# Two-layer graph network with neighbour means, edge features and normalised node rows

A Trainium2 kernel in raw Bass, and a series of changes to it. Each change is traced through the code, then its result is given.

The Sync queue loads the node rows into `x_sb` in five steps; the Vector engine takes their moments, the Activation engine normalises them, and the rows go to DRAM in `h_rows[0]`. For each group of edges Pool gathers source rows by the indices that the Activation engine wrote, the Vector engine builds one-hots of the destinations, PE multiplies, and the Vector engine adds the window into `sums`. Rounds interleave these groups with units that build `count` tables in layer 0, stored to DRAM and loaded back in layer 1, and with blocks of 256 nodes that go through the weights, a leaky slope and a store. A flag read by `general` selects this schedule or a plain looped one. Counting semaphores such as `s_used`, `s_added`, `s_idx`, `u_zero` and `n_store` order the engines, and buffers of the setup phase give their memory up to later ones.

## The inputs

The reference program's inputs, by name, type and shape:

~~~text
x: float32 [6250, 128]
src: int32 [100000]
dst: int32 [100000]
edge_attr_128: float32 [100000, 128]
L0_gnn_Wn0: float32 [128, 128]
L0_gnn_Ws0: float32 [128, 128]
L0_gnn_Wi0: float32 [128, 128]
L0_gnn_Wn1: float32 [128, 128]
L0_gnn_Ws1: float32 [128, 128]
L0_gnn_Wi1: float32 [128, 128]
~~~

## The kernel

This version passes the check below. Parts that the changes do not touch are left out, as marked.

~~~python
import concourse.bass as bass
from concourse import mybir
from contextlib import ExitStack
def gnn_program(nc, x, src, dst, edge_attr, Wn0, Ws0, Wi0, Wn1, Ws1, Wi1, out):
    fp32 = mybir.dt.float32
    bf16 = mybir.dt.bfloat16
    i32 = mybir.dt.int32
    i16 = mybir.dt.int16
    ALU = mybir.AluOpType
    ACT = mybir.ActivationFunctionType
    AX = mybir.AxisListType
    ds = bass.ds
    P = 128
    NODES, D = x.shape
    EDGES = src.shape[0]
    W = 144
    WU = 128
    BLOCK = 256
    BLOCKS = -(-NODES // BLOCK)
    COLS = BLOCKS * BLOCK
    WINDOWS = -(-COLS // W)
    TABLE = WINDOWS * W
    TAIL_N = NODES - (BLOCKS - 1) * BLOCK
    NB = 5
    STEPS = BLOCKS // NB
    TILES = 2 * BLOCKS
    UNITS = 16
    CHUNKS = 14
    UNIT = P * CHUNKS
    SPAN = 4
    ALL_CHUNKS = UNITS * CHUNKS
    HALF = ALL_CHUNKS // 2
    CW = 14
    CODES = TILES * CW
    COUNTED = UNITS * UNIT
    SLOTS = 16
    QUADS = 4
    QS = SLOTS // QUADS
    GROUP = P * SLOTS
    FULL = (EDGES - COUNTED) // GROUP
    GROUPS = FULL + 1
    TAIL_P = (EDGES - COUNTED - FULL * GROUP) // SLOTS
    ROUNDS = UNITS // 2
    GATHERED = (GROUPS, GROUPS - ROUNDS)
    POSITIONS = (0, 2, 3)
    BUILT0 = ALL_CHUNKS
    BUILT = ROUNDS * SLOTS
    assert BUILT == P
    SLOPE = (1.0 / 8.0 + 1.0 / 3.0) / 2.0
    EPS = 1e-5
    FIRST_B = 8
    LAG = 3
    AT_END = [BLOCKS - 2, BLOCKS - 1, ROUNDS - LAG, ROUNDS - LAG + 1, FIRST_B - 1]
    BATCHES = ((0, 2), (2, 5))
# ... lines 55 to 66 left out
    with ctx:
        def sb(name, shape, dt=fp32):
            return ctx.enter_context(nc.sbuf_tensor(name, shape, dt))
        def pb(name, shape):
            return ctx.enter_context(nc.psum_tensor(name, shape, fp32))
        def sem(name):
            return ctx.enter_context(nc.semaphore(name))
        h_dram = [nc.dram_tensor(f"h{layer}_rows", (COLS, D), fp32, kind="Internal").ap() for layer in range(2)]
        h_rows = [h.rearrange("(b p j) d -> p b (j d)", p=P, j=2) for h in h_dram]
        count_dram = nc.dram_tensor("count_units", (UNITS, P, TILES * WU), bf16, kind="Internal").ap()
# ... lines 77 to 117 left out
        in_u_edge = u_edge[:, 2:CHUNKS, :].rearrange("p k d -> p (k d)")
        def nth(buffer, i, count=1):
            return buffer[:, i * BLOCK:(i + count) * BLOCK]
        end_mean = [nth(in_hot, i) for i in range(5)]
        end_lone = [nth(in_hot, 5 + i) for i in range(3)] + [nth(in_u_hot, i) for i in range(2)]
        end_met = [nth(in_u_hot, 2 + i) for i in range(5)]
        end_made = [nth(in_u_edge, i) for i in range(5)]
        with ExitStack() as setup:
            def setup_sb(name, shape, dt=fp32):
                return setup.enter_context(nc.sbuf_tensor(name, shape, dt))
            setup_sb("first_part", [P, TILES, D], bf16)
            dst_i = setup_sb("dst_i", [P, GROUPS, SLOTS], i32)
            w_raw = setup_sb("w_raw", [P, 6, D])
            u_dst_i = setup_sb("u_dst_i", [P, UNITS, CHUNKS], i32)
            c_src = setup_sb("c_src", [HALF, 2, P], i32)
            c_dst = setup_sb("c_dst", [HALF, 2, P], i32)
            c_tmp = setup_sb("c_tmp", [HALF, 2, P], i32)
# ... lines 135 to 181 left out
        s_chk = sem("s_chk")
        s_w = sem("s_w")
        s_ident0 = sem("s_ident0")
        s_ident = sem("s_ident")
        s_iota = sem("s_iota")
        s_zeroed = sem("s_zeroed")
        s_cleared = sem("s_cleared")
        s_cleared_act = sem("s_cleared_act")
        s_eps = sem("s_eps")
        s_ends_part = sem("s_ends_part")
        s_ends_t = sem("s_ends_t")
        s_ends_out = sem("s_ends_out")
        s_ends = sem("s_ends")
        s_bases = sem("s_bases")
# ... lines 196 to 252 left out
        def mark(engine):
            engine.sem_inc(s_mark, 1)
        def general(engine):
            engine.wait_ge(s_base, 1)
            return engine.value_load(mixed_i[0:1, 0:1], min_val=0, max_val=1)
# ... lines 258 to 274 left out
        def rounds_1(engine, round_):
            for j in range(LAG + 1):
                round_(j, first=j)
            with engine.Fori(LAG + 1, ROUNDS - 1) as j:
                round_(j)
            round_(ROUNDS - 1, last=True)
        CLEARED_BY_DVE = 3
        IN_ROUNDS = 2 * LAG - 1 + 3 * (ROUNDS - LAG)
        assert IN_ROUNDS + len(AT_END) == BLOCKS
        KINDS = ((GROUPS, SLOTS, 1), (UNITS, CHUNKS, 0))
        X_LAYER = GROUPS * (WINDOWS - 1) + UNITS * WINDOWS
        PRODUCTS = (UNITS, UNITS + 3 * ROUNDS)
        def x_start(layer, kind):
            return layer * X_LAYER + (GROUPS * (WINDOWS - 1) if kind else 0)
        block = ctx.enter_context(nc.Block())
        @block.sync
        def _(sp):
            for c in range(STEPS):
                if c < STEPS - 1:
                    sp.dma_start(x_sb[:, c * NB:(c + 1) * NB, :], x_full[:, c * NB:(c + 1) * NB, :]).then_inc(s_x[c], 16)
                else:
                    sp.dma_start(x_sb[:, c * NB:BLOCKS - 1, :], x_full[:, c * NB:BLOCKS - 1, :]).then_inc(s_x[c], 16)
                    sp.wait_ge(s_x_pad, 1)
                    sp.dma_start(x_sb[0:TAIL_N // 2, BLOCKS - 1, :], x_tail).then_inc(s_x[c], 16)
            for table, flat in ((b_dst, dst), (b_src, src)):
                for j in range(ROUNDS):
                    e = G0 + (SPAN * j + 4) * GROUP
                    sp.dma_start(table[j * SLOTS:(j + 1) * SLOTS, :], flat[e:e + GROUP].rearrange("(k e) -> k e", e=P)
                                 ).then_inc(s_chk_b, 16)
            for n, w in enumerate((Wn0, Ws0, Wi0, Wn1, Ws1, Wi1)):
                sp.dma_start(w_raw[:, n, :], w).then_inc(s_w, 16)
            for c in range(STEPS):
                sp.wait_ge(s_norm, c + 1)
                sp.dma_start(h_rows[0][:, c * NB:(c + 1) * NB, :], x_sb[:, c * NB:(c + 1) * NB, :]).then_inc(s_h0, 16)
            sp.wait_ge(s_h0, 16 * STEPS)
            def as_rows(buffer):
                return buffer[:, :, :].rearrange("p j d -> p (j d)")
            def load_rows(layer, b, last=False):
                sp.dma_start(as_rows(row_in), h_rows[layer][:, ds(b, 1), :].rearrange("p b n -> p (b n)")
                             ).then_inc(n_row_in[layer], 16)
                if layer and last:
                    sp.dma_start(x_in[0:TAIL_N // 2, :, :].rearrange("p j d -> p (j d)"), x_tail).then_inc(n_row_in[layer], 16)
                elif layer:
                    sp.dma_start(as_rows(x_in), x_full[:, ds(b, 1), :].rearrange("p b n -> p (b n)")
                                 ).then_inc(n_row_in[layer], 16)
            def load_edges(q, g, n):
# ... lines 321 to 325 left out
                else:
                    sp.dma_start(to, edge_full[:, ds(g, 1), at].rearrange("p g n -> p (g n)")).then_inc(s_edge[q], 16)
            def store_block(layer, b, i, last=False):
                m = i + layer * BLOCKS
                sp.wait_ge(n_rows, m + 1)
                if layer and last:
                    sp.dma_start(out_tail, y_rows[0:TAIL_N // 2, :, :].rearrange("p j d -> p (j d)")
                                 ).then_inc(n_store, 16)
                elif layer:
                    sp.dma_start(out_full[:, ds(b, 1), :].rearrange("p b n -> p (b n)"), as_rows(y_rows)
                                 ).then_inc(n_store, 16)
                else:
                    sp.dma_start(h_rows[1][:, ds(b, 1), :].rearrange("p b n -> p (b n)"),
                                 x_sb[:, ds(b, 1), :].rearrange("p b n -> p (b n)")).then_inc(n_store, 16)
            def unit_rows(u):
                sp.wait_ge(u_win, u + 1)
                sp.dma_start(u_edge[:, :, :].rearrange("p k d -> p (k d)"),
                             edge_unit[:, ds(u, 1), :].rearrange("p u n -> p (u n)")).then_inc(u_rows, 16)
            def counts_of(half):
                return count[:, half, :, :].rearrange("p t w -> p (t w)")
            def store_counts(u, half):
                sp.wait_ge(u_cnt_added, CHUNKS * u + (CHUNKS + 1))
                sp.dma_start(count_units[:, ds(u, 1), :].rearrange("p u n -> p (u n)"), counts_of(half)
                             ).then_inc(u_stored, 16)
            def load_counts(u, half, used=None):
                if used is not None:
                    sp.wait_ge(u_prod, used)
                sp.dma_start(counts_of(half), count_units[:, ds(u, 1), :].rearrange("p u n -> p (u n)")
                             ).then_inc(u_count[half], 16)
# ... lines 355 to 367 left out
            def end_stores(layer):
                for i, b in enumerate(AT_END):
                    sp.wait_ge(n_rows, layer * BLOCKS + IN_ROUNDS + i + 1)
                    rows_out = end_x[:, 2 * i:2 * i + 2, :].rearrange("p k d -> p (k d)") if layer else x_sb[:, b, :]
                    if layer and b == BLOCKS - 1:
                        sp.dma_start(out_tail, rows_out[0:TAIL_N // 2, :]).then_inc(n_store, 16)
                    else:
                        sp.dma_start((out_full if layer else h_rows[1])[:, b, :], rows_out).then_inc(n_store, 16)
                sp.wait_ge(n_store, 16 * BLOCKS * (layer + 1))
            def round_(layer, j, first=None, last=False):
                steps = {4 * 0 + g: (b, i) for b, i, g in blocks_of(j, first)}
                order = [b for b, _, _ in blocks_of(j, first)]
                order.append(None if last else FIRST_B + 2 * j + 1)
                done = 0
                for gi in range(4):
                    for q in range(QUADS):
                        if not layer:
                            n = 4 * j + (3 + gi)
                            load_edges(q, None if last and gi == 3 else n, n)
                        if q == 2 and gi - 1 in steps:
                            b, i = steps[gi - 1]
                            done += 1
                            if not layer and order[done] is not None:
                                sp.wait_ge(n_rows, i + 1)
                                mark(sp)
                                load_rows(layer, order[done])
                            store_block(layer, b, i)
                            if layer and order[done] is not None:
                                load_rows(layer, order[done])
                    if not layer and gi in (0, 2):
                        u = 2 * j + gi // 2
                        if gi or first != 0:
                            store_counts(u - 1, 1 - gi // 2)
                        unit_rows(u)
            def round_1(j, first=None, last=False):
                blocks = blocks_1(j, first)
                for pos in range(3):
                    if pos - 1 in blocks:
                        b, i = blocks[pos - 1]
                        sp.wait_ge(n_rows, i + (BLOCKS + 1))
                        mark(sp)
                        if pos in blocks:
                            load_rows(1, blocks[pos][0])
                        elif not last:
                            load_rows(1, FIRST_B + 2 * j + 1)
                        store_block(1, b, i)
                    if pos == 0 and first != 0:
                        load_counts(2 * j + 1, 1, used=3 * j + UNITS)
                    if pos == 2 and not last:
                        load_counts(2 * j + 2, 0, used=3 * j + (UNITS + 2))
            sp.wait_ge(s_used, QUADS)
            for q in range(QUADS):
# ... lines 420 to 445 left out
            with sp.If(mixed_sp != 0):
# ... lines 447 to 453 left out
                with sp.Fori(0, FULL) as g:
                    sp.wait_ge(x_win, g * (WINDOWS - 1) + 1)
                    sp.dma_start(whole, edge_full[:, ds(g, 1), :].rearrange("p g n -> p (g n)")).then_inc(x_edge[0], 16)
                sp.wait_ge(x_win, FULL * (WINDOWS - 1) + 1)
                sp.dma_start(whole[0:TAIL_P, :], edge_tail).then_inc(x_edge[0], 16)
                with sp.Fori(0, UNITS) as u:
# ... lines 460 to 462 left out
                for layer in range(2):
# ... lines 464 to 469 left out
                    store_block(layer, BLOCKS - 1, BLOCKS - 1, last=True)
                    sp.wait_ge(n_store, 16 * BLOCKS * (layer + 1))
        @block.gpsimd
        def _(pool):
            pool.memset(x_sb[:, BLOCKS - 1, :], 0.0).then_inc(s_x_pad, 1)
            pool.memset(src_sb[:, FULL, :], 0).then_inc(s_idx_pad, 1)
            pool.memset(dst_i[:, FULL, :], -1).then_inc(s_idx_pad, 1)
            pool.memset(ident[:, :], 0.0).then_inc(s_ident0, 1)
            pool.memset(bound[:, 0:1], float((ROUNDS - LAG + 1) * BLOCK))
# ... lines 479 to 490 left out
            pool.affine_select(out=ident[:, :], in_=ident[:, :], compare_op=ALU.not_equal, fill=1.0,
                               base=0, pattern=[[-1, P]], channel_multiplier=1).then_inc(s_ident, 1)
            pool.memset(sums[:, 1:3, :], 0.0)
            pool.memset(sums[:, 0, COLS:TABLE], 0.0)
            pool.memset(lane[:, ALL_CHUNKS + BUILT:], 0.0)
            pool.memset(code[:, ALL_CHUNKS + BUILT:], 0.0)
            pool.memset(count[:, :, :, :], 0.0).then_inc(s_zeroed, 1)
            top = pool.to_reg(COLS - 1)
            def gather(layer, k, s_done):
                pool.indirect_dma_start(
                    out=gath[:, k, :], out_offset=None, in_=h_dram[layer][:, :],
                    in_offset=bass.IndirectOffsetOnAxis(ap=idx[:, k:k + 1], axis=0),
                    bounds_check=top, oob_is_err=False).then_inc(s_done, 16)
            def gather_groups(layer, groups):
                with pool.Fori(0, groups) as g:
                    for q in range(QUADS):
                        pool.wait_ge(s_idx, QUADS * g + (QUADS * GROUPS * layer + q + 1))
                        mark(pool)
                        for k in range(q * QS, (q + 1) * QS):
                            gather(layer, k, s_gath[q])
            pool.wait_ge(s_h0, 16 * STEPS)
            mixed_pool = None
            for layer in range(2):
                if layer:
                    pool.wait_ge(n_store, 16 * BLOCKS)
                    with pool.If(mixed_pool == 0):
                        gather_groups(layer, GATHERED[1])
# ... lines 518 to 530 left out
        def _(act):
# ... lines 532 to 535 left out
                act.dma_start(table[0:TAIL_P, FULL, :], flat[G1:EDGES].rearrange("(p k) -> p k", k=SLOTS)
                              ).then_inc(s_loaded, 16)
                act.dma_start(unit_table[:, :, :], flat[0:COUNTED].rearrange("(u p k) -> p u k", p=P, k=CHUNKS)
                              ).then_inc(s_loaded, 16)
            for table, flat in ((c_dst, dst), (c_src, src)):
                act.dma_start(table[:, :, :], flat[0:COUNTED].rearrange("(h q e) -> q h e", h=2, e=P)).then_inc(s_chk, 16)
            def std_of(c):
                tiles = slice(2 * NB * c, 2 * NB * (c + 1))
                act.wait_ge(s_mv, c + 1)
                act.activation(std[:, tiles], mv[:, tiles, 1], ACT.Sqrt, bias=eps[:, :]).then_inc(s_std, 1)
            act.wait_ge(s_eps, 1)
            std_of(0)
            for c in range(STEPS):
# ... lines 549 to 554 left out
                ins.then_inc(s_norm, 1)
            def indices(q, g, n):
                act.wait_ge(s_used, QUADS * n + (q + 1))
                act.activation(idx[:, q * QS:(q + 1) * QS],
                               src_sb[:, ds(g, 1), q * QS:(q + 1) * QS].rearrange("p g k -> p (g k)"),
                               ACT.Copy).then_inc(s_idx, 1)
            def product_out(m, node=p_node, to=made[:, :]):
                act.wait_ge(n_prod, m + 1)
                act.activation(to, node, ACT.Copy).then_inc(n_made, 1)
            def part_of_h(layer, part, c):
                if part:
                    act.wait_ge(s_rest[part - 1], layer * STEPS + c + 1)
                act.activation(h_parts[:, part, 2 * NB * c:2 * NB * (c + 1), :].rearrange("p t d -> p (t d)"),
                               x_sb[:, NB * c:NB * (c + 1), :].rearrange("p b n -> p (b n)"),
                               ACT.Copy).then_inc(s_part[part], 1)
            def code_hots(c, half):
                act.wait_ge(u_cnt, c + 1)
                act.activation(code_hot[:, half, :], iota_code[:, :], ACT.Abs, bias=code[:, ds(c, 1)]).then_inc(u_gap, 1)
                act.wait_ge(u_gap, c + 1)
                act.activation(code_hot[:, half, :], code_hot[:, half, :], ACT.Relu, bias=1.0, scale=-1.0).then_inc(u_code, 1)
            def unit_step(u, s, half, first=False, last=False):
                if s < 7:
                    for h in range(2):
                        code_hots(CHUNKS * u + (2 * s + h + 2), h)
                if s >= 5 and not last:
                    if s == 5 and first:
                        act.wait_ge(s_zeroed, 1)
                    elif s == 5:
                        act.wait_ge(u_prod, u)
                        act.wait_ge(u_stored, 16 * u)
                    third = count[:, 1 - half, (s - 5) * TILES // 3:(s - 4) * TILES // 3, :].rearrange("p t w -> p (t w)")
                    act.activation(third, third, ACT.Copy, scale=0.0).then_inc(u_zero, 1)
            def round_(layer, j, first=None):
                n0, m0 = layer * GROUPS, layer * BLOCKS
                outs = {g + 1: i for _, i, g in blocks_of(j, first)}
                for gi in range(4):
                    n = 4 * j + (3 + gi)
                    for q in range(QUADS):
                        indices(q, n, n + n0)
                        if q == 1 and gi in outs:
                            product_out(outs[gi] + m0)
                        if not layer and (gi or first != 0):
                            unit_step(2 * j + (gi - 1) // 2, (gi - 1) % 2 * 4 + q, (gi - 1) // 2 % 2,
                                      first=(first == 0 and gi in (1, 2)))
# ... lines 599 to 612 left out
            for layer in range(2):
# ... lines 614 to 617 left out
                    mixed_act = general(act)
                with act.If(mixed_act == 0):
                    if layer:
                        act.wait_ge(n_rows, BLOCKS)
                    else:
                        act.wait_ge(s_h0, 16 * STEPS)
                        for part in range(3):
                            if part == 1:
                                act.wait_ge(s_wc, 2)
                            if part == 2:
                                for q in range(QUADS):
                                    indices(q, 1, 1)
                            for c in range(STEPS):
                                part_of_h(0, part, c)
                        for c in range(CLEARED_BY_DVE, STEPS):
                            piece = x_sb[:, NB * c:NB * (c + 1), :].rearrange("p b n -> p (b n)")
                            act.activation(piece, piece, ACT.Copy, scale=0.0).then_inc(s_cleared_act, 1)
                    for g in range(1, 3):
                        for q in range(QUADS):
                            if layer or g > 1:
                                indices(q, g, g + n0)
                            if layer:
                                for part in range(3):
                                    c = QUADS * (g - 1) + q - part
                                    if 0 <= c < STEPS:
                                        part_of_h(1, part, c)
                                if g == 2:
# ... lines 645 to 661 left out
                with act.If(mixed_act != 0):
                    with act.Fori(1, GROUPS) as g:
                        for q in range(QUADS):
                            indices(q, g, g + n0)
                    act.wait_ge(s_used, QUADS * (n0 + GROUPS + 1))
                    for kind, (items, slots, w0) in enumerate(KINDS):
                        table = (src_sb, u_src)[kind]
                        with act.Fori(0, items) as g:
                            act.wait_ge(x_win, g * (WINDOWS - w0) + (x_start(layer, kind) + 1))
                            act.activation(idx[:, 0:slots], table[:, ds(g, 1), :].rearrange("p g k -> p (g k)"),
                                           ACT.Copy).then_inc(x_idx, 1)
                    with act.Fori(0, BLOCKS) as b:
                        product_out(b + m0)
        @block.vector
        def _(dve):
            chain = [0]
            def link(ins):
                chain[0] += 1
                ins.then_inc(s_chain, 1)
                dve.wait_ge(s_chain, chain[0])
# ... lines 682 to 686 left out
            def moments(c):
                dve.wait_ge(s_x[c], 32 if c == STEPS - 1 else 16)
                for t in range(2 * NB * c, 2 * NB * (c + 1)):
                    ins = dve.bn_stats(stats[:, t, :], x_sb[:, t // 2, (t % 2) * D:(t % 2 + 1) * D])
                link(ins)
                for t in range(2 * NB * c, 2 * NB * (c + 1)):
                    ins = dve.bn_aggr(mv[:, t, :], stats[:, t, :])
                ins.then_inc(s_mv, 1)
            def group_ends():
                dve.wait_ge(s_dst, 48)
                link(dve.tensor_copy(dst_sb[:, :, :], dst_i[:, :, :]))
                link(dve.tensor_reduce(ends_part[:, 1, :], dst_sb[:, :, :], AX.X, ALU.max))
                link(dve.tensor_scalar(dst_sb[:, FULL, :], dst_sb[:, FULL, :], 0.0, float(2 * TABLE), ALU.is_lt, ALU.mult))
                link(dve.tensor_tensor(dst_sb[:, FULL, :], dst_sb[:, FULL, :], dst_i[:, FULL, :], ALU.add))
                dve.tensor_reduce(ends_part[:, 0, :], dst_sb[:, :, :], AX.X, ALU.min).then_inc(s_ends_part, 1)
            moments(0)
            for c in range(STEPS):
                if c + 1 < STEPS:
                    moments(c + 1)
                else:
                    group_ends()
                tiles = slice(2 * NB * c, 2 * NB * (c + 1))
                dve.wait_ge(s_std, c + 1)
                link(dve.reciprocal(rstd[:, tiles], std[:, tiles]))
                dve.scalar_tensor_tensor(shift[:, tiles], mv[:, tiles, 0], -1.0, rstd[:, tiles],
                                         ALU.mult, ALU.mult).then_inc(s_shift, 1)
            dve.wait_ge(s_chk, 32)
            link(dve.tensor_copy(u_dst[:, :, :], u_dst_i[:, :, :]))
            built = [t[:, :].unsqueeze(1) for t in (b_src, b_dst, b_tmp, b_tile, b_lane_f, b_code_f)]
            counted = [t[:, :, :] for t in (c_src, c_dst, c_tmp, c_tile, c_lane_f, c_code_f)]
            dve.wait_ge(s_chk_b, 2 * 16 * ROUNDS)
            for (_, c_d, _, _, _, code_f), least, most in ((counted, c_ends[:, 0, :], c_ends[:, 1, :]),
                                                          (built, b_ends[:, 0:1], b_ends[:, 1:2])):
                link(dve.tensor_copy(code_f, c_d))
                link(dve.tensor_reduce(least, code_f, AX.X, ALU.min))
                dve.tensor_reduce(most, code_f, AX.X, ALU.max).then_inc(s_chk_part, 1)
            for (c_s, _, tmp, tile, lane_f, code_f), least in ((counted, c_ends[:, 0, :]), (built, b_ends[:, 0:1])):
                rows_, parts_ = c_s.shape[0], c_s.shape[1]
# ... lines 725 to 729 left out
                link(dve.tensor_tensor(tile, tile, tmp, ALU.add))
                dve.scalar_tensor_tensor(code_f, tile, float(-CW), code_f, ALU.mult, ALU.add).then_inc(s_chk_part, 1)
            for i, op in enumerate((ALU.min, ALU.max)):
                dve.wait_ge(s_ends_t, i + 1)
                dve.tensor_reduce(ends_group[:, i:i + 1], p_cnt[0:GROUPS, i, 0:P], AX.X, op).then_inc(s_ends_out, 1)
            dve.wait_ge(s_ends, 1)
            link(dve.tensor_copy(ends[:, :, :], p_blk[0:1, 0:2 * GROUPS].rearrange("o (i g) -> o i g", i=2)))
# ... lines 737 to 747 left out
                def items(ap, each=each):
                    return ap.rearrange("o (u c) -> o u c", c=each)
# ... lines 750 to 782 left out
            link(dve.tensor_tensor(u_dst[:, :, :], u_dst[:, :, :],
                                   base_all[:, GROUPS:GROUPS + UNITS].unsqueeze(2).broadcast_to([P, UNITS, CHUNKS]),
                                   ALU.subtract))
            dve.wait_ge(s_zeroed, 1)
            def one_hots(to, table, k, g, s_ready):
                width = to.shape[2]
# ... lines 789 to 794 left out
            def add_window(layer, start, s_done):
                into = sums[:, 1, ds(start, W)] if layer else sums[:, :, ds(start, W)]
                dve.tensor_tensor(into, into, p_main[:, 0, 0:W] if layer else p_main[:, :, 0:W],
                                  ALU.add).then_inc(s_done, 1)
            def base_of(g):
                return dve.value_load(base_i[0:1, ds(g, 1)], min_val=0, max_val=TABLE - W)
            def add_group(layer, g, n):
                base = base_of(g)
                dve.wait_ge(s_used, QUADS * n + 2 * QUADS)
                add_window(layer, base, s_added)
            def group(layer, g, n, first=False, after=None, last_g=None, built_added=None):
                for q in range(QUADS):
                    if q == QUADS - 1 and not first:
                        if built_added is not None:
                            dve.wait_ge(u_prod_added, built_added)
                        add_group(layer, g - 1 if last_g is None else last_g, n - 1)
                    dve.wait_ge(s_used, QUADS * n + (q + 1))
                    one_hots(hot, dst_sb, slice(q * QS, (q + 1) * QS), g, s_hot)
                    if after:
                        after(q)
            def lane_hots(c, half):
                dve.tensor_scalar(lane_hot[:, half, :], iota_lane[:, :], lane[:, ds(c, 1)], None,
                                  ALU.is_equal).then_inc(u_lane, 1)
            def add_counts(c, counts, h):
# ... lines 819 to 821 left out
                dve.tensor_tensor(into, into, p_cnt[:, :, 0:CODES // 2].rearrange("p i (t w) -> p i t w", w=CW),
                                  ALU.add).then_inc(u_cnt_added, 1)
                lane_hots(c + 2, h)
            def add_product(layer, item, v, width=WU):
                base = base_of(item)
                dve.wait_ge(u_prod, v + 1)
                into = sums[:, layer, ds(base, width)]
                dve.tensor_tensor(into, into, p_prod[:, 0:width], ALU.add).then_inc(u_prod_added, 1)
            def add_unit_windows(u):
                base = base_of(u + GROUPS)
                dve.wait_ge(u_win, u + 2)
                into = sums[:, 1:3, ds(base, WU)]
                dve.tensor_tensor(into, into, p_unit[:, 0:2 * WU].rearrange("p (i w) -> p i w", i=2),
                                  ALU.add).then_inc(u_win_added, 1)
            def unit_step(u, s, half, first=False):
                if s < 7:
                    if s == 0 and not first:
                        add_unit_windows(u - 1)
                        dve.wait_ge(u_zero, 3 * u)
                        mark(dve)
                    add_counts(CHUNKS * u + 2 * s, count[:, half, :, :], 0)
# ... lines 843 to 852 left out
            def mean_of(to, cols, total):
                return dve.scalar_tensor_tensor(to, sums[:, 2, cols], 1.0, total, ALU.min, ALU.mult)
# ... lines 855 to 870 left out
            def leaky(layer, i, buffer=made[:, :]):
                dve.wait_ge(n_made, i + (layer * BLOCKS + 1))
                dve.scalar_tensor_tensor(buffer, buffer, SLOPE, buffer,
                                         ALU.mult, ALU.max).then_inc(n_act, 1)
# ... lines 875 to 883 left out
            def end_cols(batch):
                i0, i1 = BATCHES[batch]
                return slice(AT_END[i0] * BLOCK, (AT_END[i0] + i1 - i0) * BLOCK)
            def end_rdegs():
                for batch in range(2):
                    cols = end_cols(batch)
                    dve.tensor_scalar(sums[:, 2, cols], sums[:, 2, cols], 0.5, None, ALU.max).then_inc(n_wide, 1)
                for batch in range(2):
                    cols = end_cols(batch)
                    dve.wait_ge(n_wide, batch + 1)
                    dve.reciprocal(sums[:, 2, cols], sums[:, 2, cols]).then_inc(n_wide, 1)
            def end_means(layer, batch):
                i0, i1 = BATCHES[batch]
# ... lines 897 to 900 left out
                else:
                    dve.tensor_tensor(means, sums[:, 0, cols], sums[:, 1, cols], ALU.add).then_inc(n_wide, 1)
                    dve.wait_ge(n_wide, 5 + batch)
                    mean_of(means, cols, means)
            def end_parts(layer, i):
                dve.wait_ge(n_in, layer * BLOCKS + IN_ROUNDS + i + 1)
                own_parts(layer, AT_END[i], end_in[i], end_lone[i], end_met[i])
            def end_rows_out(layer, i):
                dve.wait_ge(n_out, layer * BLOCKS + IN_ROUNDS + i + 1)
                if layer:
                    to = end_x[:, 2 * i:2 * i + 2, :]
                    dve.tensor_tensor(to, end_in[i], to, ALU.add).then_inc(n_rows, 1)
                else:
                    dve.tensor_copy(x_sb[:, AT_END[i], :].rearrange("p (j d) -> p j d", j=2), end_in[i]
                                    ).then_inc(n_rows, 1)
            def end_blocks(layer):
                def act_on(i):
                    leaky(layer, IN_ROUNDS + i, end_made[i])
# ... lines 919 to 936 left out
            def weights_out():
                for i in range(2):
                    dve.wait_ge(s_wt, i + 1)
                    dve.tensor_copy(wT[:, 3 * i:3 * i + 3, :],
                                    p_cnt[:, i, 0:3 * D].rearrange("p (n d) -> p n d", n=3)).then_inc(s_wc, 1)
            def codes_out():
                dve.wait_ge(s_chk_t, 1)
                dve.tensor_copy(lane[:, 0:BUILT0 + BUILT], p_cnt[:, 0, 0:BUILT0 + BUILT])
                link(dve.tensor_copy(code[:, 0:BUILT0 + BUILT], p_cnt[:, 1, 0:BUILT0 + BUILT]))
                dve.sem_inc(s_chk_out, 1)
            def rest_of_h(layer, part, c):
                dve.wait_ge(s_part[part], layer * STEPS + c + 1)
                piece = x_sb[:, NB * c:NB * (c + 1), :].rearrange("p b n -> p (b n)")
                dve.tensor_tensor(piece, piece, h_parts[:, part, 2 * NB * c:2 * NB * (c + 1), :].rearrange(
                    "p t d -> p (t d)"), ALU.subtract).then_inc(s_rest[part], 1)
            def round_(layer, j, first=None):
                n0 = layer * GROUPS
                todo = blocks_of(j, first)
                at_group = {g: (b, i) for b, i, g in todo}
                for gi in range(4):
                    n = 4 * j + (3 + gi)
                    def after(q, gi=gi):
                        if not layer and (gi or first != 0):
                            u = 2 * j + (gi - 1) // 2
                            unit_step(u, (gi - 1) % 2 * 4 + q, (gi - 1) // 2 % 2, first=(first == 0 and gi in (1, 2)))
                        if gi - 1 in at_group and q == 1:
                            leaky(layer, at_group[gi - 1][1])
                        if gi - 1 in at_group and q == 2:
                            rows(layer, *at_group[gi - 1])
                    group(layer, n, n + n0, after=after)
                    if gi in at_group:
                        dve.wait_ge(s_added, n + (n0 + 1))
                        parts(layer, *at_group[gi])
            def add_built(c):
                for h in range(2):
                    add_counts(c + h, count_b, h)
# ... lines 973 to 1005 left out
            for layer in range(2):
# ... lines 1007 to 1013 left out
                chained = chain[0]
                with dve.If(mixed_dve == 0):
                    if not layer:
                        for part in range(2):
                            for c in range(STEPS):
                                rest_of_h(0, part, c)
                        for h in range(2):
                            lane_hots(h, h)
                        for c in range(CLEARED_BY_DVE):
                            dve.wait_ge(s_part[2], c + 1)
                            dve.memset(x_sb[:, NB * c:NB * (c + 1), :], 0.0).then_inc(s_cleared, 1)
                        dve.wait_ge(s_cleared, CLEARED_BY_DVE)
                        dve.wait_ge(s_cleared_act, STEPS - CLEARED_BY_DVE)
                    else:
                        dve.wait_ge(n_store, 16 * BLOCKS)
                        dve.memset(count_b, 0.0).then_inc(b_zero, 1)
                    for g in range(1, 3):
                        def split(q, g=g):
                            for part in range(2):
# ... lines 1033 to 1051 left out
                        add_unit_windows(UNITS - 1)
                    add_group(layer, GROUPS - 1, sum(GATHERED[:layer + 1]) - 1)
                    end_blocks(layer)
                with dve.If(mixed_dve != 0):
                    if not layer:
                        dve.wait_ge(s_h0, 16 * STEPS)
                        dve.memset(sums[:, 0, 0:COLS], 0.0).then_inc(s_cleared, 1)
                        dve.wait_ge(s_cleared, 1)
                    with dve.Fori(1, GROUPS) as g:
                        group(layer, g, g + n0)
                    add_group(layer, GROUPS - 1, n0 + GROUPS - 1)
                    dve.wait_ge(s_added, n0 + GROUPS + 1)
                    for kind, (items, slots, w0) in enumerate(KINDS):
                        table = (dst_sb, u_dst)[kind]
                        moves = x_start(layer, kind) + layer * (GROUPS + 2 * UNITS) + kind * GROUPS
                        per_item = WINDOWS - w0 + 1 + kind
                        with dve.Fori(0, items) as g:
                            here = table[:, ds(g, 1), :].rearrange("p g k -> p (g k)")
                            if kind:
                                dve.tensor_scalar(here, here, float(W), None, ALU.add).then_inc(x_moved, 1)
                                dve.wait_ge(x_moved, g * per_item + (moves + 1))
                                mark(dve)
                            with dve.Fori(0, WINDOWS - w0) as w:
                                m = g * (WINDOWS - w0) + w + x_start(layer, kind)
                                dve.tensor_scalar(here, here, float(-W), None, ALU.add).then_inc(x_moved, 1)
                                dve.wait_ge(x_moved, g * per_item + w + (moves + kind + 1))
                                one_hots(hot, table, slice(0, slots), g, x_hot)
                                dve.wait_ge(x_win, m + 2)
                                add_window(layer, (w + w0) * W, x_added)
                                dve.wait_ge(x_added, m + 2)
                            dve.tensor_scalar(here, here, float((WINDOWS - 1) * W), None, ALU.add).then_inc(x_moved, 1)
                            dve.wait_ge(x_moved, g * per_item + (moves + per_item))
                    with dve.Fori(0, BLOCKS) as b:
# ... lines 1085 to 1089 left out
        def _(pe):
# ... lines 1091 to 1094 left out
            pe.wait_ge(s_ident, 1)
            pe.wait_ge(s_ends_part, 1)
            for i in range(2):
                nc.tensor.transpose(p_cnt[0:GROUPS, i, 0:P], ends_part[:, i, :], ident[:, :]).then_inc(s_ends_t, 1)
            pe.wait_ge(s_chk_part, 2)
            for i in range(2):
# ... lines 1101 to 1119 left out
            def turn_weights():
                pe.wait_ge(s_w, 16 * 6)
                pe.wait_ge(s_chk_out, 1)
                for i in range(2):
# ... lines 1124 to 1126 left out
            def ones_of(hots, k):
                return hots[:, k, :].bitcast(bf16).rearrange("p (w t) -> p w t", t=2)[:, :, 1]
# ... lines 1129 to 1135 left out
            def group(layer, n, after=None):
                pe.wait_ge(s_added, n + 1)
                for q in range(QUADS):
                    pe.wait_ge(s_hot, QUADS * n + (q + 1))
                    pe.wait_ge(s_gath[q], 16 * QS * n + 16 * QS)
                    if not layer:
                        pe.wait_ge(s_edge[q], 16 * n + 16)
                    for k in range(q * QS, (q + 1) * QS):
                        ins = slot(layer, k)
                    ins.then_inc(s_used, 1)
                    if after:
                        after(q)
# ... lines 1148 to 1158 left out
            def unit_product(u, half, s):
                product(u, count[:, half, :, :], TILES * s // 5, TILES * (s + 1) // 5,
                        (u_cnt_added, CHUNKS * u + (CHUNKS + 1)))
# ... lines 1162 to 1170 left out
            UNIT_EDGES = {5: range(0, 7), 6: range(7, 12), 7: range(12, CHUNKS)}
# ... lines 1172 to 1191 left out
            def turn_in(layer, i):
                loads = 16 * (layer + 1)
                pe.wait_ge(n_row_in[layer], loads * i + loads)
                turn(row_in, p_in)
            def turn(rows, to):
                for j in range(2):
                    ins = nc.tensor.transpose(to[:, j, :], rows[:, j, :], ident[:, :])
                ins.then_inc(n_in, 1)
# ... lines 1200 to 1211 left out
                def take(i):
                    turn(end_rows[:, 2 * i:2 * i + 2, :], end_in[i])
                def make(i):
                    products(layer, IN_ROUNDS + i, end_node[i], end_mean[i], end_met[i], end_lone[i])
                def give(i):
                    turn_out(layer, IN_ROUNDS + i, end_made[i], end_in[i])
# ... lines 1218 to 1232 left out
            def whole_block(layer, i):
                turn_in(layer, i)
                products(layer, i)
                turn_out(layer, i)
            def round_(layer, j, first=None):
                n0 = layer * GROUPS
                at_group = {g: i for _, i, g in blocks_of(j, first)}
                for gi in range(4):
                    if gi in at_group:
                        turn_in(layer, at_group[gi])
                    def after(q, gi=gi):
                        s = gi % 2 * 4 + q
                        if gi in at_group and q == 1:
                            products(layer, at_group[gi])
                        if gi in at_group and q == 2:
                            turn_out(layer, at_group[gi])
                        u = 2 * j + gi // 2
                        unit_step(u, s, gi // 2, first=(first == 0 and gi < 2))
                    group(layer, 4 * j + (n0 + 3 + gi), after=after)
# ... lines 1252 to 1284 left out
                        def build(q, g=g):
                            for h in range(2):
                                chunk(BUILT0 + 8 * (g - 1) + 2 * q + h, h)
# ... lines 1288 to 1317 left out
_INS = ['x', 'src', 'dst', 'edge_attr_128', 'L0_gnn_Wn0', 'L0_gnn_Ws0', 'L0_gnn_Wi0',
        'L0_gnn_Wn1', 'L0_gnn_Ws1', 'L0_gnn_Wi1']
def kernel(**inputs):
# ... lines 1321 to 1326 left out
    for name in _INS:
        a = _np.ascontiguousarray(inputs[name])
        arrays[f"in_{name}"] = a
        args.append(nc.dram_tensor(f"in_{name}", a.shape, _mybir.dt.from_np(a.dtype), kind="ExternalInput").ap())
    args.append(nc.dram_tensor("out_0", inputs['x'].shape, _mybir.dt.float32, kind="ExternalOutput").ap())
# ... lines 1332 to 1335 left out
~~~

## The check

Each version is built for the chip and then run in the instruction-level simulator with its race detector on. The run must end, and the outputs must be finite and agree with the reference within bounds. A version can fail by a data race (a PSUM bank conflict among them), a semaphore race, a deadlock, NaN or inf, wrong values, a read of memory that it has not written, or a refusal by the build. The simulator fills memory that was never written with NaN and refuses most reads of bytes that still belong to an earlier tile.

## Change 1, to the kernel above

~~~diff
--- before.py
+++ after.py
@@ -125,7 +125,6 @@
         with ExitStack() as setup:
             def setup_sb(name, shape, dt=fp32):
                 return setup.enter_context(nc.sbuf_tensor(name, shape, dt))
-            setup_sb("first_part", [P, TILES, D], bf16)
             dst_i = setup_sb("dst_i", [P, GROUPS, SLOTS], i32)
             w_raw = setup_sb("w_raw", [P, 6, D])
             u_dst_i = setup_sb("u_dst_i", [P, UNITS, CHUNKS], i32)
@@ -186,7 +185,6 @@
         s_iota = sem("s_iota")
         s_zeroed = sem("s_zeroed")
         s_cleared = sem("s_cleared")
-        s_cleared_act = sem("s_cleared_act")
         s_eps = sem("s_eps")
         s_ends_part = sem("s_ends_part")
         s_ends_t = sem("s_ends_t")
@@ -278,7 +276,6 @@
             with engine.Fori(LAG + 1, ROUNDS - 1) as j:
                 round_(j)
             round_(ROUNDS - 1, last=True)
-        CLEARED_BY_DVE = 3
         IN_ROUNDS = 2 * LAG - 1 + 3 * (ROUNDS - LAG)
         assert IN_ROUNDS + len(AT_END) == BLOCKS
         KINDS = ((GROUPS, SLOTS, 1), (UNITS, CHUNKS, 0))
@@ -301,8 +298,6 @@
                     e = G0 + (SPAN * j + 4) * GROUP
                     sp.dma_start(table[j * SLOTS:(j + 1) * SLOTS, :], flat[e:e + GROUP].rearrange("(k e) -> k e", e=P)
                                  ).then_inc(s_chk_b, 16)
-            for n, w in enumerate((Wn0, Ws0, Wi0, Wn1, Ws1, Wi1)):
-                sp.dma_start(w_raw[:, n, :], w).then_inc(s_w, 16)
             for c in range(STEPS):
                 sp.wait_ge(s_norm, c + 1)
                 sp.dma_start(h_rows[0][:, c * NB:(c + 1) * NB, :], x_sb[:, c * NB:(c + 1) * NB, :]).then_inc(s_h0, 16)
@@ -539,6 +534,8 @@
                               ).then_inc(s_loaded, 16)
             for table, flat in ((c_dst, dst), (c_src, src)):
                 act.dma_start(table[:, :, :], flat[0:COUNTED].rearrange("(h q e) -> q h e", h=2, e=P)).then_inc(s_chk, 16)
+            for n, w in enumerate((Wn0, Ws0, Wi0, Wn1, Ws1, Wi1)):
+                act.dma_start(w_raw[:, n, :], w).then_inc(s_w, 16)
             def std_of(c):
                 tiles = slice(2 * NB * c, 2 * NB * (c + 1))
                 act.wait_ge(s_mv, c + 1)
@@ -621,21 +618,13 @@
                         act.wait_ge(n_rows, BLOCKS)
                     else:
                         act.wait_ge(s_h0, 16 * STEPS)
+                        act.wait_ge(s_wc, 2)
                         for part in range(3):
-                            if part == 1:
-                                act.wait_ge(s_wc, 2)
-                            if part == 2:
-                                for q in range(QUADS):
-                                    indices(q, 1, 1)
                             for c in range(STEPS):
                                 part_of_h(0, part, c)
-                        for c in range(CLEARED_BY_DVE, STEPS):
-                            piece = x_sb[:, NB * c:NB * (c + 1), :].rearrange("p b n -> p (b n)")
-                            act.activation(piece, piece, ACT.Copy, scale=0.0).then_inc(s_cleared_act, 1)
                     for g in range(1, 3):
                         for q in range(QUADS):
-                            if layer or g > 1:
-                                indices(q, g, g + n0)
+                            indices(q, g, g + n0)
                             if layer:
                                 for part in range(3):
                                     c = QUADS * (g - 1) + q - part
@@ -692,24 +681,21 @@
                 for t in range(2 * NB * c, 2 * NB * (c + 1)):
                     ins = dve.bn_aggr(mv[:, t, :], stats[:, t, :])
                 ins.then_inc(s_mv, 1)
-            def group_ends():
-                dve.wait_ge(s_dst, 48)
-                link(dve.tensor_copy(dst_sb[:, :, :], dst_i[:, :, :]))
-                link(dve.tensor_reduce(ends_part[:, 1, :], dst_sb[:, :, :], AX.X, ALU.max))
-                link(dve.tensor_scalar(dst_sb[:, FULL, :], dst_sb[:, FULL, :], 0.0, float(2 * TABLE), ALU.is_lt, ALU.mult))
-                link(dve.tensor_tensor(dst_sb[:, FULL, :], dst_sb[:, FULL, :], dst_i[:, FULL, :], ALU.add))
-                dve.tensor_reduce(ends_part[:, 0, :], dst_sb[:, :, :], AX.X, ALU.min).then_inc(s_ends_part, 1)
             moments(0)
             for c in range(STEPS):
                 if c + 1 < STEPS:
                     moments(c + 1)
-                else:
-                    group_ends()
                 tiles = slice(2 * NB * c, 2 * NB * (c + 1))
                 dve.wait_ge(s_std, c + 1)
                 link(dve.reciprocal(rstd[:, tiles], std[:, tiles]))
                 dve.scalar_tensor_tensor(shift[:, tiles], mv[:, tiles, 0], -1.0, rstd[:, tiles],
                                          ALU.mult, ALU.mult).then_inc(s_shift, 1)
+            dve.wait_ge(s_dst, 48)
+            link(dve.tensor_copy(dst_sb[:, :, :], dst_i[:, :, :]))
+            link(dve.tensor_reduce(ends_part[:, 1, :], dst_sb[:, :, :], AX.X, ALU.max))
+            link(dve.tensor_scalar(dst_sb[:, FULL, :], dst_sb[:, FULL, :], 0.0, float(2 * TABLE), ALU.is_lt, ALU.mult))
+            link(dve.tensor_tensor(dst_sb[:, FULL, :], dst_sb[:, FULL, :], dst_i[:, FULL, :], ALU.add))
+            dve.tensor_reduce(ends_part[:, 0, :], dst_sb[:, :, :], AX.X, ALU.min).then_inc(s_ends_part, 1)
             dve.wait_ge(s_chk, 32)
             link(dve.tensor_copy(u_dst[:, :, :], u_dst_i[:, :, :]))
             built = [t[:, :].unsqueeze(1) for t in (b_src, b_dst, b_tmp, b_tile, b_lane_f, b_code_f)]
@@ -1017,13 +1003,11 @@
                         for part in range(2):
                             for c in range(STEPS):
                                 rest_of_h(0, part, c)
+                        dve.wait_ge(s_part[2], STEPS)
                         for h in range(2):
                             lane_hots(h, h)
-                        for c in range(CLEARED_BY_DVE):
-                            dve.wait_ge(s_part[2], c + 1)
-                            dve.memset(x_sb[:, NB * c:NB * (c + 1), :], 0.0).then_inc(s_cleared, 1)
-                        dve.wait_ge(s_cleared, CLEARED_BY_DVE)
-                        dve.wait_ge(s_cleared_act, STEPS - CLEARED_BY_DVE)
+                        dve.memset(sums[:, 0, 0:COLS], 0.0).then_inc(s_cleared, 1)
+                        dve.wait_ge(s_cleared, 1)
                     else:
                         dve.wait_ge(n_store, 16 * BLOCKS)
                         dve.memset(count_b, 0.0).then_inc(b_zero, 1)
~~~

The change drops first_part, moves weight loads to the Activation queue and group_ends' work past the normalising loop, and clears sums with one Vector memset. Two things are to be checked: whether every reader of the setup buffers has finished before part_of_h writes h_parts, and whether the memset of sums[:, 0, 0:COLS] follows every read of x_sb and precedes every add_window.

`dst_i`, `u_dst_i` and the `c_` tables are read by Vector setup code that stands above the definition of `weights_out`, so its copies queue behind those reads on a strict FIFO. It waits on `s_wt` for the weights turned out of `w_raw`, and `turn_weights` itself waits for `s_chk_out` after `codes_out`. Its two copies raise `s_wc` to 2. `act.wait_ge(s_wc, 2)` now precedes all three parts, so even part 0 is written to `h_parts` after those readers, with no need of `first_part`.

STEPS is 25 // 5 = 5. `part_of_h` starts once `s_h0` is 80, so the stores out of `x_sb` have ended. `rest_of_h` reads `x_sb` earlier on the Vector queue, and the five part 2 copies, each behind `s_rest[1]`, raise `s_part[2]` to 5, which `dve.wait_ge(s_part[2], STEPS)` awaits. The memset covers all 6400 columns and `s_cleared` is awaited at 1; the group loop with its `add_group` calls stands below. `indices` still runs for group 1, then 2, so `s_idx` counts the same eight calls.

Verdict: it passes the check.

Result: the version passed the check.

## Change 2, on top of change 1

~~~diff
--- before.py
+++ after.py
@@ -1039,8 +1039,8 @@
                 with dve.If(mixed_dve != 0):
                     if not layer:
                         dve.wait_ge(s_h0, 16 * STEPS)
-                        dve.memset(sums[:, 0, 0:COLS], 0.0).then_inc(s_cleared, 1)
-                        dve.wait_ge(s_cleared, 1)
+                        dve.memset(sums[:, 0, 0:COLS], 0.0).then_inc(u_zero, 1)
+                        dve.wait_ge(u_zero, 1)
                     with dve.Fori(1, GROUPS) as g:
                         group(layer, g, g + n0)
                     add_group(layer, GROUPS - 1, n0 + GROUPS - 1)
~~~

In the mixed branch, the layer 0 memset of sums[:, 0, 0:COLS] now increments u_zero instead of s_cleared, and the wait after it follows suit. Two things are to be checked: whether u_zero is zero and has no other incrementer when that wait runs, so that 1 means the memset is done, and whether no wait on u_zero reached in that run counts only unit_step's increments.

`general` loads one value, 0 or 1, from `mixed_i[0:1, 0:1]` for each engine, so a run takes the `!= 0` blocks everywhere or nowhere. The `.then_inc(u_zero, 1)` of `unit_step` on the Activation engine is reached through `round_`, which also issues `indices` for groups 3 and up. In the mixed block `with act.Fori(1, GROUPS) as g:` issues `indices` for all of those itself; then come the `x_idx` copies and `product_out`. No third is cleared there, so `u_zero` is 0 when the memset runs. Under `if not layer` it runs once and raises `u_zero` to 1 on completion; the wait for 1 therefore holds the groups back until `sums` is clear.

The wait `dve.wait_ge(u_zero, 3 * u)` sits in the Vector `unit_step`, called from the `after` of `round_`. The mixed block calls `group(layer, g, g + n0)` with `after` left at `None`, so it meets no such wait. With a value of 0 the changed memset is not executed, the unmixed one raises `s_cleared`, and 3 per unit is exactly the three thirds.

Verdict: it passes the check.

Result: the version passed the check.

## Change 3, on top of change 2

~~~diff
--- before.py
+++ after.py
@@ -184,7 +184,6 @@
         s_ident = sem("s_ident")
         s_iota = sem("s_iota")
         s_zeroed = sem("s_zeroed")
-        s_cleared = sem("s_cleared")
         s_eps = sem("s_eps")
         s_ends_part = sem("s_ends_part")
         s_ends_t = sem("s_ends_t")
@@ -489,7 +488,7 @@
             pool.memset(sums[:, 0, COLS:TABLE], 0.0)
             pool.memset(lane[:, ALL_CHUNKS + BUILT:], 0.0)
             pool.memset(code[:, ALL_CHUNKS + BUILT:], 0.0)
-            pool.memset(count[:, :, :, :], 0.0).then_inc(s_zeroed, 1)
+            pool.memset(count[:, 0, :, :], 0.0).then_inc(s_zeroed, 1)
             top = pool.to_reg(COLS - 1)
             def gather(layer, k, s_done):
                 pool.indirect_dma_start(
@@ -574,9 +573,7 @@
                     for h in range(2):
                         code_hots(CHUNKS * u + (2 * s + h + 2), h)
                 if s >= 5 and not last:
-                    if s == 5 and first:
-                        act.wait_ge(s_zeroed, 1)
-                    elif s == 5:
+                    if s == 5 and not first:
                         act.wait_ge(u_prod, u)
                         act.wait_ge(u_stored, 16 * u)
                     third = count[:, 1 - half, (s - 5) * TILES // 3:(s - 4) * TILES // 3, :].rearrange("p t w -> p (t w)")
@@ -1006,8 +1003,8 @@
                         dve.wait_ge(s_part[2], STEPS)
                         for h in range(2):
                             lane_hots(h, h)
-                        dve.memset(sums[:, 0, 0:COLS], 0.0).then_inc(s_cleared, 1)
-                        dve.wait_ge(s_cleared, 1)
+                        dve.memset(sums[:, 0, 0:COLS], 0.0).then_inc(u_zero, 1)
+                        dve.wait_ge(u_zero, 1)
                     else:
                         dve.wait_ge(n_store, 16 * BLOCKS)
                         dve.memset(count_b, 0.0).then_inc(b_zero, 1)
~~~

The change removes s_cleared, signals the unmixed clearing of sums on u_zero, limits Pool's memset of count to half 0, and drops Activation's s_zeroed wait. Two things are to be checked: whether count[:, 1] holds finite values when unit_step first scales it by 0.0, and whether u_zero reaching 3 * u means that unit_step's three thirds are cleared.

Pool's memset now writes `count[:, 0, :, :]`, half 0 alone. In the Activation engine's `round_` with j = 0 and first = 0, gi = 2 gives u = 0, half = 0 and s = 4 + q, so q = 1 reaches s = 5 with `first` true. `s == 5 and not first` is false, so the waits on `u_prod` and `u_stored` are skipped. The operand `third` is `count[:, 1, 0:16, :]`, and unit 0's counts go to half 0, so half 1 has had no write. `act.activation(third, third, ACT.Copy, scale=0.0)` must read its input to scale it: the first clear reads unwritten memory. On a chip the same line need not leave zero where the old bytes are NaN or infinite, since zero times those is not zero.

The memset of `sums` adds 1 to `u_zero`. At u = 1, `dve.wait_ge(u_zero, 3 * u)` asks 3, met by that 1 and two thirds, so `add_counts` may enter half 1 while its last third is being cleared. This second fault needs two thirds of unit 0 done; the unwritten read is at the first, and the version stops there.

Verdict: it reads memory that it has not written, or goes out of bounds.

Result: the version read memory that it had not written, or went out of bounds.

~~~text
RuntimeError: Attempt to read data for sbuf tensor count (id: 21) accessed memory that's uninitialized
~~~

## Change 4, on top of change 1

~~~diff
--- before.py
+++ after.py
@@ -399,13 +399,12 @@
                 for pos in range(3):
                     if pos - 1 in blocks:
                         b, i = blocks[pos - 1]
-                        sp.wait_ge(n_rows, i + (BLOCKS + 1))
+                        store_block(1, b, i)
                         mark(sp)
                         if pos in blocks:
                             load_rows(1, blocks[pos][0])
                         elif not last:
                             load_rows(1, FIRST_B + 2 * j + 1)
-                        store_block(1, b, i)
                     if pos == 0 and first != 0:
                         load_counts(2 * j + 1, 1, used=3 * j + UNITS)
                     if pos == 2 and not last:
~~~

In round_1, store_block for a finished block is issued before the next load_rows, and the separate n_rows wait at that place goes. Two things are to be checked: whether the n_rows wait inside store_block covers the reuse of row_in and x_in by load_rows, and whether y_rows is rewritten only after n_store shows its store complete.

`store_block(1, b, i)` sets m = i + 1 * BLOCKS and opens with `sp.wait_ge(n_rows, m + 1)`, that is i + 26. The removed line asked `i + (BLOCKS + 1)`, the same i + 26. Sync's order becomes that wait, the store, `mark(sp)`, then `load_rows`. Each load that overwrites `row_in` and `x_in` therefore still stands behind the count that says block i's rows are out, at the same threshold on the same queue.

The store reads `y_rows` and writes `out_full`; the loads read `h_rows[1]` and `x_full` and write `row_in` and `x_in`. Neither waits for the other, and in the version it starts from both were likewise issued with only the already met `n_rows` wait between them, so the swap lets no new pair overlap. Each block still has one store here, adding 16 to `n_store` on completion, and the stores keep their order among themselves. A threshold on `n_store` guarding `y_rows` thus names the same store, which is issued sooner. The store waits only on `n_rows`, so the loads behind it gain no new dependence.

Verdict: it passes the check.

Result: the version passed the check.

## Change 5, to the kernel above

~~~diff
--- before.py
+++ after.py
@@ -621,21 +621,13 @@
                         act.wait_ge(n_rows, BLOCKS)
                     else:
                         act.wait_ge(s_h0, 16 * STEPS)
+                        act.wait_ge(s_wc, 2)
                         for part in range(3):
-                            if part == 1:
-                                act.wait_ge(s_wc, 2)
-                            if part == 2:
-                                for q in range(QUADS):
-                                    indices(q, 1, 1)
                             for c in range(STEPS):
                                 part_of_h(0, part, c)
-                        for c in range(CLEARED_BY_DVE, STEPS):
-                            piece = x_sb[:, NB * c:NB * (c + 1), :].rearrange("p b n -> p (b n)")
-                            act.activation(piece, piece, ACT.Copy, scale=0.0).then_inc(s_cleared_act, 1)
                     for g in range(1, 3):
                         for q in range(QUADS):
-                            if layer or g > 1:
-                                indices(q, g, g + n0)
+                            indices(q, g, g + n0)
                             if layer:
                                 for part in range(3):
                                     c = QUADS * (g - 1) + q - part
~~~

The Activation engine waits for s_wc before all three parts, issues the indices calls for group 1 in the later group loop, and no longer clears its pieces of x_sb. Two things are to be checked: whether indices runs once per group and quad in the order that s_idx counts, and whether the Vector engine's wait on s_cleared_act is met with all of x_sb zeroed.

In layer 0, n0 is 0, and the loop `for g in range(1, 3)` now calls `indices(q, g, g + n0)` for four quads of group 1 and then four of group 2. That is eight calls in rising order, one per group and quad, as `s_idx` counts them. The first place holds.

STEPS is 5 and `CLEARED_BY_DVE` is 3. The Vector engine zeroes pieces 0 to 2 of `x_sb` and then waits `dve.wait_ge(s_cleared_act, STEPS - CLEARED_BY_DVE)`, that is 2. The two increments were those of the deleted copies for pieces 3 and 4, so the semaphore stays at 0 and both pieces stay uncleared.

The Vector engine never reaches `group` for g = 1, where `add_group` for group 0 stands. PE's group 1 waits `pe.wait_ge(s_added, n + 1)`, 2, for that add. With group 0 done `s_used` is 8; the Activation engine passes group 1 (5 to 8) but stops at group 2, which asks 9 and needs PE's group 1. Pool then lacks `s_idx` 9 for group 2. Every engine waits behind the Vector engine: a deadlock.

Verdict: it deadlocks.

Result: the version deadlocked.

~~~text
DeadlockException: Deadlock detected!
simulate(): machine quiescent with 9 timeline(s) still parked — deadlock:
  The program has branches, so an instruction said to be still to come may never run.
  Core 0: DVE is stuck at I-3764 (EventSemaphore, just before kernel.py:781): s_cleared_act (Sem116) is 0 and must be >= 2. Nothing found on this core adds to it.
  Core 0: ACT is stuck at I-1387 (Activation, kernel.py:558): s_used (Sem153) is 8 and must be >= 9. PE I-10804 (Matmult, kernel.py:1126) would add 1, but comes 13 instructions after I-10791, where PE is stuck; 163 more instructions would add to it.
  Core 0: PL is stuck at I-1010 (EventSemaphore, just before kernel.py:500): s_idx (Sem143) is 8 and must be >= 9. ACT I-1387 (Activation, kernel.py:558) would add 1, but ACT is stuck at it; 159 more instructions would add to it.
[cut]
~~~

## Change 6, to the kernel above

~~~diff
--- before.py
+++ after.py
@@ -301,8 +301,6 @@
                     e = G0 + (SPAN * j + 4) * GROUP
                     sp.dma_start(table[j * SLOTS:(j + 1) * SLOTS, :], flat[e:e + GROUP].rearrange("(k e) -> k e", e=P)
                                  ).then_inc(s_chk_b, 16)
-            for n, w in enumerate((Wn0, Ws0, Wi0, Wn1, Ws1, Wi1)):
-                sp.dma_start(w_raw[:, n, :], w).then_inc(s_w, 16)
             for c in range(STEPS):
                 sp.wait_ge(s_norm, c + 1)
                 sp.dma_start(h_rows[0][:, c * NB:(c + 1) * NB, :], x_sb[:, c * NB:(c + 1) * NB, :]).then_inc(s_h0, 16)
@@ -539,6 +537,8 @@
                               ).then_inc(s_loaded, 16)
             for table, flat in ((c_dst, dst), (c_src, src)):
                 act.dma_start(table[:, :, :], flat[0:COUNTED].rearrange("(h q e) -> q h e", h=2, e=P)).then_inc(s_chk, 16)
+            for n, w in enumerate((Wn0, Ws0, Wi0, Wn1, Ws1, Wi1)):
+                act.dma_start(w_raw[:, n, :], w).then_inc(s_w, 16)
             def std_of(c):
                 tiles = slice(2 * NB * c, 2 * NB * (c + 1))
                 act.wait_ge(s_mv, c + 1)
~~~

The six weight loads into w_raw move from the Sync queue to the Activation queue, after the c_dst and c_src loads. Two things are to be checked: whether s_w reaches 16 * 6 only once all of w_raw has landed, ahead of turn_weights, and whether the bytes of w_raw belong to no other live buffer from the new issue point until s_wc reaches 2.

The Activation queue issues six loads, one per `w_raw[:, n, :]`, each with `.then_inc(s_w, 16)`. By the Trainium skill (DMA: Bandwidth & Descriptors) only the full 16 of a DMA means that all its data landed. Six DMAs can give at most 96, so `pe.wait_ge(s_w, 16 * 6)` passes only when each has given its whole 16, whatever order they finish in. No wait stands between them and the `c_src` loads, which `turn_weights` already needs through `s_chk` and `s_chk_out`, so they are issued without waiting for `turn_weights`, and it reads `w_raw` after the 96.

`w_raw` is allocated in the `setup` stack beside `c_src` and `c_dst`, so the loads ahead on the same queue fill other bytes. The later owner is `h_parts`. `first_part`, the first setup buffer, has the size of one part, TILES × D in bf16, and takes the place of part 0. Parts 1 and 2 follow `act.wait_ge(s_wc, 2)`, and `s_wc` rises in `weights_out` only after `s_wt` reports the weights turned. `w_raw` is thus loaded and read before its bytes change hands.

Verdict: it passes the check.

Result: the version passed the check.
